# A change to a kernel

A Trainium2 kernel in raw Bass. Each change is traced through the code before it is run; then its result is given, and at the end why.

## The inputs

From the reference program:

~~~python
kernel_name = 'mk_seq_postln_d1_jaxref_r4_c45933'
_drawn_inputs = setup_inputs
def setup_inputs(seed: int=0):
    np.random.seed(seed)
    _w = jnp.asarray
    def _L0_attn_setup():
        import jax, jax.numpy as jnp
        import numpy as np
        K_FACTOR = 0.5
        key = jax.random.key(seed)
        k1, k2, k3, k4 = jax.random.split(key, 4)
        B, S, H, I = (1, 512, 1024, 2752)
        x = jax.random.normal(k1, (B, S, H), dtype=jnp.float32)
        w_gate = jax.random.normal(k2, (I, H), dtype=jnp.float32) * 0.02
        w_up = jax.random.normal(k3, (I, H), dtype=jnp.float32) * 0.02
        w_down = jax.random.normal(k4, (H, I), dtype=jnp.float32) * 0.02
        return {'x': x, 'w_gate': w_gate, 'w_up': w_up, 'w_down': w_down}
    _L0_attn_in = _L0_attn_setup()
    def _L0_ffn_setup():
        import jax, jax.numpy as jnp
        import numpy as np
        LORA_SCALING = 1.0 / 2.0
        def _qlora_linear(x, wq, A, B):
            w = jnp.tile(wq, (1, 4))
            base = x @ w.T
            lora = x @ A.T @ B.T
            return base + lora * LORA_SCALING
        key = jax.random.key(seed)
        ks = jax.random.split(key, 10)
        d, h, r = (1024, 2752, 2)
        return {'x': jax.random.normal(ks[0], (16, 1, d), dtype=jnp.float32), 'w1q': jax.random.normal(ks[1], (h, d // 4), dtype=jnp.float32) * 0.02, 'a1': jax.random.normal(ks[2], (r, d), dtype=jnp.float32) * 0.02, 'b1': jax.random.normal(ks[3], (h, r), dtype=jnp.float32) * 0.02, 'w3q': jax.random.normal(ks[4], (h, d // 4), dtype=jnp.float32) * 0.02, 'a3': jax.random.normal(ks[5], (r, d), dtype=jnp.float32) * 0.02, 'b3': jax.random.normal(ks[6], (h, r), dtype=jnp.float32) * 0.02, 'w2q': jax.random.normal(ks[7], (d, h // 4), dtype=jnp.float32) * 0.02, 'a2': jax.random.normal(ks[8], (r, h), dtype=jnp.float32) * 0.02, 'b2': jax.random.normal(ks[9], (d, r), dtype=jnp.float32) * 0.02}
    _L0_ffn_in = _L0_ffn_setup()
    _d = {'L0_attn_x': _L0_attn_in['x'], 'L0_attn_w_gate': _L0_attn_in['w_gate'], 'L0_attn_w_up': _L0_attn_in['w_up'], 'L0_attn_w_down': _L0_attn_in['w_down'], 'L0_ffn_w1q': _L0_ffn_in['w1q'], 'L0_ffn_a1': _L0_ffn_in['a1'], 'L0_ffn_b1': _L0_ffn_in['b1'], 'L0_ffn_w3q': _L0_ffn_in['w3q'], 'L0_ffn_a3': _L0_ffn_in['a3'], 'L0_ffn_b3': _L0_ffn_in['b3'], 'L0_ffn_w2q': _L0_ffn_in['w2q'], 'L0_ffn_a2': _L0_ffn_in['a2'], 'L0_ffn_b2': _L0_ffn_in['b2']}
    _x0 = _d['L0_attn_x']
    _d['L0_attn_x'] = jax.random.normal(jax.random.fold_in(jax.random.key(seed), 1), (2, 1024, 1024), dtype=_x0.dtype)
    del _x0
    return _d
def setup_inputs(seed=0):
    import zlib
    import numpy as np
    out = dict(_drawn_inputs(seed))
    spreads = {}
    factors = {'L0_ffn_a1': 8.0,
     'L0_ffn_b1': 8.0,
     'L0_ffn_a3': 8.0,
     'L0_ffn_b3': 8.0,
     'L0_ffn_a2': 8.0,
     'L0_ffn_b2': 8.0}
    for name, (base, spread) in spreads.items():
        noise = np.random.default_rng([zlib.crc32(name.encode()), seed]).standard_normal(out[name].shape)
        drawn = base * np.exp(spread * noise) if base else spread * noise
        out[name] = jnp.asarray(drawn.astype(out[name].dtype))
    for name, factor in factors.items():
        out[name] = (out[name] * factor).astype(out[name].dtype)
    return out
~~~

## The kernel

This version passes the check below. Parts that the changes do not touch are left out, as marked.

~~~python
from contextlib import ExitStack
import concourse.bass as bass
from concourse import mybir
F32 = mybir.dt.float32
F32R = mybir.dt.float32r
I8 = mybir.dt.int8
I16 = mybir.dt.int16
I32 = mybir.dt.int32
ALU = mybir.AluOpType
ACT = mybir.ActivationFunctionType
AX = mybir.AxisListType
RMAX = bass.bass_isa.ReduceOp.max
P = 128
TOK, H, I = 2048, 1024, 2752
TB = 512
NB = TOK // TB
NT = TB // P
KH = H // P
CW = 344
NJ = I // CW
KEEP_FROM = I // 2
NC = -(-I // P)
LASTC = I - (NC - 1) * P
# ... lines 24 to 32 stand in the diff
KQ = HQ // P
IQ = I // Q4
CQ = -(-IQ // P)
LASTQ = IQ - (CQ - 1) * P
R = 2
# ... lines 38 to 44 stand in the diff
    return P if c < CQ - 1 else LASTQ
class Steps:
    def __init__(self, eng, sem):
        self.eng, self.sem, self.base, self.n, self.outer = eng, sem, 0, 0, []
    def mark(self, ins):
        ins.then_inc(self.sem, 1)
        self.n += 1
        return self
    def done(self):
        self.eng.wait_ge(self.sem, self.base + self.n)
    def done_apart(self, passed):
        self.done()
        self.eng.sem_inc(passed, 1)
    def loop(self, i, per):
        self.outer.append((self.base, self.n))
        self.base, self.n = self.base + self.n + i * per, 0
    def end(self, per, count):
        assert self.n == per, (self.n, per)
        base, n = self.outer.pop()
        self.base, self.n = base, n + per * count
def program(nc, xT, xtok, wg, wu, wd, w13, w13t, w2, a13, a2, b1, b3, b2, out):
    x1 = nc.dram_tensor("x1", (NB, P, NT, H), F32, kind="Internal").ap()
    with ExitStack() as ctx:
        def sem(name):
            return ctx.enter_context(nc.semaphore(name))
# ... lines 70 to 74 left out
        at = {"next": start}
        def sb(name, shape, dt, size, offset=None):
            n = size
            for d in shape[1:]:
                n *= d
            o = at["next"] if offset is None else offset
            if offset is None:
                at["next"] = -(-(o + n) // 32) * 32
                assert at["next"] <= start + room, (name, at["next"] - start)
            at[name] = o
            return nc.alloc_sbuf_tensor_at(name, shape, dt, offset=o)
        v = sb("v", [P, NT, I], F32, 4)
        hTh = sb("hTh", [P, NC, TB], F32R, 4)
# ... lines 88 to 102 stand in the diff
        hc = sb("hc", [P, 2, NT], F32, 4)
        le = sb("le", [P, 2, NT], F32, 4)
        qa = sb("qa", [P, 2, NT], F32, 4)
        qb = sb("qb", [P, 2, NT], F32, 4)
# ... lines 107 to 113 stand in the diff
        bad = sb("bad", [P, 1], F32, 4)
        flag = sb("flag", [P, 1], F32, 4)
# ... lines 116 to 124 left out
        over = {"at": at["v"]}
# ... lines 126 to 132 left out
        w2h = put("w2h", [P, CQ, H], F32R)
# ... lines 134 to 136 left out
        a2raw = put("a2raw", [P, Q4, CQ, R], F32)
        a13s = put("a13s", [P, KH, 2 * R], F32)
        keep = put("keep", [P, 2], F32)
        t2s = put("t2s", [P, TB], F32R)
# ... lines 141 to 151 stand in the diff
        xsl = put("xsl", [P, KQ, TB], F32R)
        lg = put("lg", [P, TB], F32R)
        lu = put("lu", [P, TB], F32R)
        th = put("th", [P, TB], F32R)
# ... lines 156 to 163 left out
        over["at"] = over_bt
        braw = put("braw", [P, I + H], F32)
        over["at"] = at["wh"]
        hqh = put("hqh", [P, CQ, TB], F32R)
# ... lines 168 to 174 stand in the diff
        t_done, t_hi, t_lo = sem("t_done"), sem("t_hi"), sem("t_lo")
        d_done, d_evac = sem("d_done"), sem("d_evac")
        probe, signs = sem("probe"), sem("signs")
        bad_ready, flag_ready = sem("bad_ready"), sem("flag_ready")
        x_in, ve_ready, rstd_ready, nb_ready, norm_done, x1_out = (
            sem("x_in"), sem("ve_ready"), sem("rstd_ready"), sem("nb_ready"), sem("norm_done"), sem("x1_out"))
        xa_in = [sem(f"xa_in{i}") for i in range(2)]
        small_in, b_zero, b_in, b_ready, a_ready, keep_ready = (
            sem("small_in"), sem("b_zero"), sem("b_in"), sem("b_ready"), sem("a_ready"), sem("keep_ready"))
        l_fold = sem("l_fold")
        x1t_done, x1t_ready, t1_done, l_ready = sem("x1t_done"), sem("x1t_ready"), sem("t1_done"), sem("l_ready")
        gg_done, uu_done, s_done, h_done, f_done = (
            sem("gg_done"), sem("uu_done"), sem("s_done"), sem("h_done"), sem("f_done"))
# ... lines 188 to 201 stand in the diff
            return base - 4 + min(i, 2) + 1 if i < 4 else base + i - 4 + 1
        def free_u(i, base, first):
            if first or i >= 4:
                return base + i - 4 + 1
# ... lines 206 to 250 stand in the diff
                for c0, n in ((0, CQ - 1), (CQ - 1, 1)):
                    rows = rows_of(c0)
                    sp.dma_start(a2raw[0:rows, q, c0:c0 + n, :],
                                 a2[q * IQ + c0 * P:q * IQ + c0 * P + n * rows, :].rearrange("(c p) r -> p c r", p=rows))\
                        .then_inc(small_in, 16)
            sp.wait_ge(b_zero, 1)
            for g in range(3):
                for i, (src, c0) in enumerate(((b1, 0), (b3, 0), (b2, I), (b2, I))):
                    r0 = 32 * g + R * (i % 2)
                    sp.dma_start(braw[r0:r0 + R, c0:c0 + src.shape[1]], src).then_inc(b_in, 16)
            def load_xa(b):
                sp.wait_ge(x1_out, 16 * NT * (b + 1))
                for t in range(NT):
                    if t >= 2 or not (isinstance(b, int) and b == 0):
                        sp.wait_ge(x1t_done, NT * b + t - 1)
# ... lines 266 to 279 stand in the diff
                    pass
                else:
                    sp.wait_ge(out_done, 16 * NT * b)
                sp.dma_start(y[:, :, :], x1[bass.ds(b, 1), :, :, :].rearrange("o p t h -> (o p) t h"))\
                    .then_inc(y_in, 16)
            load_13(0, (0,))
            load_xa(0)
            load_13(0, range(1, CQ))
            load_y(0)
            with sp.Fori(1, NB) as b:
# ... lines 290 to 293 left out
            sp.wait_ge(out_done, 16 * NT * NB)
        @block.gpsimd
        def _(pool):
# ... lines 297 to 299 left out
                                    pattern=[[-1, P]], channel_multiplier=1).then_inc(consts, 1)
            nc.gpsimd.iota(iota8[:], pattern=[[1, 8]], base=0, channel_multiplier=0,
# ... lines 302 to 323 stand in the diff
                for d in range(4):
                    one(base + ND - 4 + d, d, P if d < 2 else LASTC)
            def flagged(b):
                pool.wait_ge(bad_ready, b + 1)
                pool.sem_inc(passed_pool, 1)
                nc.gpsimd.partition_all_reduce(flag[:, 0:1], bad[:, 0:1], P, RMAX).then_inc(flag_ready, 1)
# ... lines 330 to 351 stand in the diff
            nc.gpsimd.affine_select(out=keep[:, 0:1], in_=keep[:, 0:1], compare_op=ALU.is_ge, fill=0.0, base=R - 1,
                                    pattern=[[0, 1]], channel_multiplier=-1).then_inc(keep_ready, 1)
            nc.gpsimd.affine_select(out=keep[:, 1:2], in_=keep[:, 1:2], compare_op=ALU.is_ge, fill=0.0, base=-R,
                                    pattern=[[0, 1]], channel_multiplier=1).then_inc(keep_ready, 1)
            pool.wait_ge(pe_used, USED2)
            nc.gpsimd.memset(braw[0:LR, :], 0.0).then_inc(b_zero, 1)
            for i, z in enumerate((lg, lu, t2s)):
# ... lines 359 to 365 stand in the diff
                    pool.wait_ge(hh_done, STEPS * b + m + 1)
                    nc.gpsimd.tensor_tensor(h2l[0:rows, m % 2, :], h2[0:rows, m % 2, :],
                                            h2h[0:rows, m % 2, :].bitcast(F32), ALU.subtract).then_inc(hl_done, 1)
                def low_q(c):
                    rows = rows_of(c)
                    pool.wait_ge(qh_done, CQ * b + c + 1)
                    nc.gpsimd.tensor_tensor(hql[0:rows, c, :], fold[0:rows, :], hqh[0:rows, c, :].bitcast(F32),
                                            ALU.subtract).then_inc(ql_done, 1)
# ... lines 374 to 390 left out
            steps_2(NB - 1, True)
            inv_std(2 * NB - 1)
# ... lines 393 to 443 stand in the diff
                        for h in range(2):
                            st.done()
# ... lines 446 to 465 stand in the diff
                    act.wait_ge(t_done, NC * b + c + 1)
                    if c == 0:
                        act.wait_ge(x1_out, 16 * NT * b)
                    nc.scalar.copy(hTh[0:rows, c, :], banks[c % 8][0:rows, :]).then_inc(t_hi, 1)
            def norm(b1, n, dst, sent):
                act.wait_ge(nb_ready, n + 1)
                for t in range(NT):
                    nc.scalar.activation(y[:, t, :], y[:, t, :], ACT.Identity, scale=rstd[:, t:t + 1],
                                         bias=nbias[:, t:t + 1]).then_inc(norm_done, 1)
                for t in range(NT):
# ... lines 476 to 525 stand in the diff
                    act.wait_ge(t1_done, NT * b + t)
                    act.wait_ge(l_fold, NT * b + t)
                for i in range(2):
                    nc.scalar.copy(x1T[:, 4 * i:4 * i + 4, :].rearrange("p k t -> p (k t)"), banks[5 + i][:, :])\
                        .then_inc(x1t_ready, 1)
            def steps_2(b, last):
                def high_h(m):
# ... lines 533 to 536 left out
                    nc.scalar.copy(h2h[0:rows, m % 2, :], h2[0:rows, m % 2, :]).then_inc(hh_done, 1)
                def high_q(c):
                    rows = rows_of(c)
                    act.wait_ge(f_done, CQ * b + c + 1)
                    nc.scalar.copy(hqh[0:rows, c, :], fold[0:rows, :]).then_inc(qh_done, 1)
# ... lines 542 to 563 left out
            nc.scalar.mul(b13[0:LR, :], braw[0:LR, 0:I], LORA).then_inc(b_ready, 1)
            nc.scalar.mul(b2s[0:LR, :], braw[0:LR, I:I + H], LORA).then_inc(b_ready, 1)
# ... lines 566 to 573 left out
        def _(dve):
# ... lines 575 to 583 left out
            def take_gate(b):
                with dve.Fori(0, NJ // 2) as jj:
                    st.loop(jj, 16)
                    for q in range(2):
                        for t in range(NT):
                            dve.wait_ge(g_freed, 8 + 4 * NJ * b + 8 * jj + 4 * q + t + 1)
# ... lines 590 to 599 left out
            def count(b, r):
# ... lines 601 to 605 left out
                dve.wait_ge(signs, ROUNDS * b + r + 1)
# ... lines 607 to 612 left out
            def search(b):
# ... lines 614 to 620 left out
                for r in range(ROUNDS):
# ... lines 622 to 638 left out
                    step(V.tensor_tensor(qa[:, 0, :], qa[:, 0, :], qb[:, 1, :], ALU.mult))
# ... lines 640 to 648 stand in the diff
                        st.done_apart(passed_dve)
                        step(V.max(out=cand[:, 8 * c:8 * c + 8], in_=scr[:]))
                    st.done_apart(passed_dve)
                    step(V.max(out=top8[:], in_=cand[:]))
# ... lines 653 to 663 left out
                dve.sem_inc(passed_dve, 1)
# ... lines 665 to 667 left out
                with dve.Else():
                    dve.sem_inc(exact_s, EXACT)
# ... lines 670 to 760 left out
            def turned(b):
                for c in range(NC):
                    rows = P if c < NC - 1 else LASTC
                    dve.wait_ge(t_hi, NC * b + c + 1)
                    V.tensor_tensor(hTl[0:rows, c, :], banks[c % 8][0:rows, :], hTh[0:rows, c, :].bitcast(F32),
                                    ALU.subtract).then_inc(t_lo, 1)
# ... lines 767 to 775 left out
            with dve.Fori(1, NB) as b:
# ... lines 777 to 780 left out
                used = used_base(b, False)
# ... lines 782 to 820 left out
            def steps_2(b):
                for m in range(STEPS):
# ... lines 823 to 836 left out
                    elif q > 1:
                        st.done()
                        ins = V.tensor_tensor(fold[0:rows, :], fold[0:rows, :], h2[0:rows, m % 2, :], ALU.add)
                        if q == 3:
                            ins.then_inc(f_done, 1)
                            dve.wait_ge(f_done, CQ * b + c + 1)
# ... lines 843 to 864 left out
            V.scalar_tensor_tensor(out=b13[64:LR, :], in0=braw[64:LR, 0:I], scalar=LORA,
                                   in1=b13[64:LR, :].bitcast(F32), op0=ALU.mult, op1=ALU.subtract).then_inc(b_ready, 1)
            V.scalar_tensor_tensor(out=b2s[64:LR, :], in0=braw[64:LR, I:I + H], scalar=LORA,
                                   in1=b2s[64:LR, :].bitcast(F32), op0=ALU.mult, op1=ALU.subtract).then_inc(b_ready, 1)
# ... lines 869 to 888 left out
        def _(pe):
            pe.wait_ge(consts, 2)
            def three(dst, ah, al, bh, bl, start, stop):
# ... lines 892 to 902 stand in the diff
                                    if k == 0:
                                        pe.wait_ge(freed, 4 * NJ * b + 8 * jj + 4 * q + t + 1)
                                    tt = slice(t * P, (t + 1) * P)
                                    ins = three(banks[4 * q + t][:, 0:CW], xTh[:, k, tt], xTl[:, k, tt], wh[:, w],
                                                wl[:, w], k == 0, k == KH - 1)
                                    if k == KH - 1 and t < NT - 1:
                                        ins.then_inc(done, 1)
                            ins.then_inc(pe_used, 1)
            def down(b1, base):
                for c in range(NC):
                    rows = P if c < NC - 1 else LASTC
                    for n in range(2):
                        d = 2 * c + n
                        pe.wait_ge(lo_done, base + d + 1)
                        w = slice((d % 4) * 512, (d % 4 + 1) * 512)
                        for t in range(NT):
                            tt = slice(t * P, (t + 1) * P)
                            ins = three(banks[2 * t + n][:, :], hTh[0:rows, c, tt], hTl[0:rows, c, tt],
                                        wh[0:rows, w], wl[0:rows, w], c == 0, c == NC - 1)
                            if c == NC - 1 and t < NT - 1:
                                ins.then_inc(d_done, 1)
                        ins.then_inc(pe_used, 1)
            def turn(b):
                pe.wait_ge(u_freed, 8 + 4 * NJ * (b + 1))
                for c in range(NC):
                    rows = P if c < NC - 1 else LASTC
                    if c >= 8:
                        pe.wait_ge(t_lo, NC * b + c - 8 + 1)
                        pe.sem_inc(passed_pe, 1)
                    for t in range(NT):
# ... lines 933 to 956 stand in the diff
                    pe.wait_ge(x1t_ready, 2 * (NT * b + t))
                for k in range(KH):
# ... lines 959 to 961 left out
            def low_rank(b, t):
                pe.wait_ge(x1t_ready, 2 * (NT * b + t + 1))
                if t == 0:
                    pe.sem_inc(passed_pe, 1)
                for k in range(KH):
                    ins = nc.tensor.matmul(banks[7][0:2 * R, t * P:(t + 1) * P], a13s[:, k, :], x1T[:, k, :],
# ... lines 968 to 974 stand in the diff
                    rows = rows_of(c)
                    pe.wait_ge(hl_done, STEPS * b + m + 1)
                    pe.sem_inc(passed_pe, 1)
                    w = a2s[0:rows, q, c, :]
                    i1 = nc.tensor.matmul(banks[4][0:2 * R, :], w, h2h[0:rows, m % 2, :], start=m == 0, stop=False)
                    if frees:
                        i1.then_inc(pe_used, 4)
                    nc.tensor.matmul(banks[4][0:2 * R, :], w, h2l[0:rows, m % 2, :], start=False,
                                     stop=m == STEPS - 1).then_inc(t2_done, 1)
                for m in range(STEPS):
                    c, q = m // Q4, m % Q4
                    rows = rows_of(c)
                    if q == 0:
                        pe.wait_ge(lo_done, base + 4 * c + 4)
                        pe.sem_inc(passed_pe, 1)
                    for i, (low_x, done) in enumerate(((lg, gg_done), (lu, uu_done))):
                        dst = banks[2 * (m % 2) + i][0:rows, :]
                        if m >= 2:
                            pe.wait_ge((s_done, h_done)[i], STEPS * b + m - 1)
                            pe.sem_inc(passed_pe, 1)
# ... lines 995 to 998 left out
                        nc.tensor.matmul(dst, b13[0:LR, mm], low_x[0:LR, :], start=False, stop=True).then_inc(done, 1)
# ... lines 1000 to 1003 left out
            def down_2(b, t):
                if t == 0:
                    pe.wait_ge(ql_done, CQ * (b + 1))
                    pe.sem_inc(passed_pe, 1)
                elif t >= 2:
                    pe.wait_ge(e_evac, 2 * NT * b + 2 * (t - 1))
                    pe.sem_inc(passed_pe, 1)
                tt = slice(t * P, (t + 1) * P)
                for n in range(2):
                    dst, w = banks[2 * (t % 2) + n][:, :], slice(n * 512, (n + 1) * 512)
# ... lines 1014 to 1017 left out
                    if t == 0 and n == 0:
                        pe.wait_ge(t2_ready, b + 1)
                        pe.sem_inc(passed_pe, 1)
                    nc.tensor.matmul(dst, t2s[0:LR, tt], b2s[0:LR, w], start=False, stop=True).then_inc(e_done, 1)
# ... lines 1022 to 1024 left out
                turn_x(0, t)
                low_rank(0, t)
# ... lines 1027 to 1033 stand in the diff
                    turn_x(b + 1, t)
                    down_2(b, t)
# ... lines 1036 to 1039 left out
def kernel(L0_attn_x, L0_attn_w_gate, L0_attn_w_up, L0_attn_w_down, L0_ffn_w1q, L0_ffn_a1, L0_ffn_b1, L0_ffn_w3q,
# ... lines 1041 to 1045 left out
    xT = np.ascontiguousarray(x.reshape(NB, TB, KH, P).transpose(0, 3, 2, 1)).reshape(NB, P, KH * TB)
# ... lines 1047 to 1052 left out
    w13 = np.ascontiguousarray(full.transpose(2, 0, 4, 5, 1, 3)).reshape(CQ - 1, 2, KQ, P, Q4 * P)
    w13t = np.ascontiguousarray(w[:, :, (CQ - 1) * P:].transpose(0, 3, 4, 1, 2)).reshape(2, KQ, P, Q4 * LASTQ)
    a13 = np.concatenate([np.asarray(L0_ffn_a1), np.asarray(L0_ffn_a3)]).reshape(2 * R, KH, P)
    def turned(a):
        return np.ascontiguousarray(np.asarray(a).T)
# ... lines 1058 to 1067 left out
~~~

## The check

Each version is built for the chip and then run in the instruction-level simulator with its race detector on. The run must end, and the outputs must be finite and agree with the reference within bounds. A version can fail by a data race, a semaphore race, a deadlock, NaN or inf, wrong values, a read of memory that it has not written, or a refusal by the build. The simulator fills memory that was never written with NaN and refuses most reads of bytes that still belong to an earlier tile.

## Change 1, to the kernel above

~~~diff
--- before.py
+++ after.py
@@ -24,9 +24,7 @@
 ROUNDS = 6
 BIG = 1.0e30
 EPS = 1e-5
-NX, NG, ND, NU = KH, NJ * KH // 2, 2 * NC, NJ * KH // 2
-RAW0 = NX + NG + NU
-RAWB = NX + NG + ND + NU
+NG, ND, NU = NJ * KH // 2, 2 * NC, NJ * KH // 2
 USED0, USEDB = NG + NU, NG + ND + NU
 Q4 = 4
 HQ = H // Q4
@@ -38,7 +36,6 @@
 LORA = 0.5
 STEPS = CQ * Q4
 LR = 96
-RAW2 = RAW0 + RAWB * (NB - 1) + ND
 NW2, NW13 = 2 * CQ, 4 * CQ
 USED2 = USED0 + USEDB * (NB - 1) + ND
 def rows_of(c):
@@ -88,15 +85,16 @@
         hTl = sb("hTl", [P, NC, TB], F32R, 4)
         xTh = sb("xTh", [P, KH, TB], F32R, 4)
         xTl = sb("xTl", [P, KH, TB], F32R, 4)
-        raw = sb("raw", [P, 2, 2 * CW], F32, 4)
         wh = sb("wh", [P, 8 * CW], F32R, 4)
         wl = sb("wl", [P, 8 * CW], F32R, 4)
+        x_in_place = sb("x_in_place", [P, KH, TB], F32, 4, offset=at["xTl"])
+        w_in_place = sb("w_in_place", [P, 8 * CW], F32, 4, offset=at["wl"])
         sgn = sb("sgn", [P, NT, I], I8, 1)
         junkd = sb("junkd", [P, I], I8, 1)
         junka = sb("junka", [P, I // 2], I8, 1)
         ident = sb("ident", [P, P], F32, 4)
         y = sb("y", [P, NT, H], F32, 4, offset=at["hTh"])
-        scr = sb("scr", [P, I // 4], F32, 4, offset=at["junkd"])
+        scr = sb("scr", [P, I // 2], F32, 4)
         mags = sb("mags", [P, NT, NJ], F32, 4)
         tc = sb("tc", [P, 2, NT], F32, 4)
         lc = sb("lc", [P, 2, NT], F32, 4)
@@ -107,7 +105,7 @@
         negt = sb("negt", [P, NT], F32, 4)
         ssum = sb("ssum", [P, 2, 2], F32, 4)
         sadd = sb("sadd", [P, 2], F32, 4)
-        cand = sb("cand", [P, 32], F32, 4)
+        cand = sb("cand", [P, 16], F32, 4)
         top8 = sb("top8", [P, 8], F32, 4)
         pick = sb("pick", [P, 8], F32, 4)
         iota8 = sb("iota8", [P, 8], F32, 4)
@@ -141,11 +139,13 @@
         assert over["at"] <= at["hTh"]
         over["at"] = at["xTh"]
         w2l = put("w2l", [P, CQ, H], F32R)
+        w2_in_place = sb("w2_in_place", [P, CQ, H], F32, 4, offset=at["w2l"])
         xa = put("xa", [P, 2, H], F32)
-        assert over["at"] <= at["raw"]
+        assert over["at"] <= at["wh"]
         over["at"] = at["hTh"] + NT * H * 4
         w13h = put("w13h", [P, 8, 512], F32R)
         w13l = put("w13l", [P, 8, 512], F32R)
+        w13_in_place = sb("w13_in_place", [P, 8, 512], F32, 4, offset=at["w13l"])
         x1T = put("x1T", [P, KH, P], F32)
         xf = put("xf", [P, KQ, P], F32)
         xsh = put("xsh", [P, KQ, TB], F32R)
@@ -168,7 +168,11 @@
         hql = put("hql", [P, CQ, TB], F32R)
         assert over["at"] <= at["junkd"]
         banks = [bank(f"bank{i}") for i in range(8)]
-        raw_in = [sem(f"raw_in{i}") for i in range(2)]
+        raw_in = [sem(f"raw_in{i}") for i in range(4)]
+        x_raw = [sem(f"x_raw{i}") for i in range(KH)]
+        x_hi, x_lo = sem("x_hi"), sem("x_lo")
+        w2_raw = [sem(f"w2_raw{i}") for i in range(NW2)]
+        w2_hi, w2_lo = sem("w2_hi"), sem("w2_lo")
         hi_done, lo_done, pe_used = sem("hi_done"), sem("lo_done"), sem("pe_used")
         g_done, g_freed = sem("g_done"), sem("g_freed")
         u_done, u_freed = sem("u_done"), sem("u_freed")
@@ -188,14 +192,15 @@
         hh_done, hl_done, t2_done, t2_ready = sem("hh_done"), sem("hl_done"), sem("t2_done"), sem("t2_ready")
         qh_done, ql_done, e_done, e_evac, y_in, out_done = (
             sem("qh_done"), sem("ql_done"), sem("e_done"), sem("e_evac"), sem("y_in"), sem("out_done"))
-        passed_dve, passed_pool, passed_pe = sem("passed_dve"), sem("passed_pool"), sem("passed_pe")
+        passed_dve, passed_pool, passed_pe, passed_sp = (
+            sem("passed_dve"), sem("passed_pool"), sem("passed_pe"), sem("passed_sp"))
         exact_s = sem("exact_s")
         consts, dve_s, act_s, pool_s = sem("consts"), sem("dve_s"), sem("act_s"), sem("pool_s")
         block = ctx.enter_context(nc.Block())
-        def raw_base(b, first):
-            return 0 if first else RAW0 + RAWB * (b - 1)
         def used_base(b, first):
             return 0 if first else USED0 + USEDB * (b - 1)
+        def landed(base, i):
+            return 4 * base + 16 * (i // 4) + 16
         def free_g(i, b, first):
             return (used_base(b, first) + i - 4 + 1) if (i >= 4 or not first) else None
         def free_d(i, base):
@@ -206,45 +211,68 @@
             return base - 4 + min(i + 1, 3) + 1
         @block.sync
         def _(sp):
-            def load(n, slot, src, width):
-                if n is not None:
-                    sp.wait_ge(lo_done, n - 1)
-                sp.dma_start(raw[0:src.shape[0], slot, 0:width], src).then_inc(raw_in[slot], 16)
-            def load_x(b, base, first):
-                for k in range(NX):
-                    load(None if first and k < 2 else base + k, k % 2, xT[bass.ds(b, 1), :, k * TB:(k + 1) * TB]
-                         .rearrange("o p n -> (o p) n"), TB)
+            def load(slot, dst, src, free):
+                if free is not None:
+                    sp.wait_ge(pe_used, free)
+                    sp.sem_inc(passed_sp, 1)
+                sp.dma_start(dst, src).then_inc(raw_in[slot], 16)
+            def load_gu_piece(w, chunk, i, free):
+                c, s = i % 4 * 2 * CW, slice(i % 4 * 2 * CW, (i % 4 + 1) * 2 * CW)
+                load(i % 4, w_in_place[:, s],
+                     w[bass.ds(chunk, 1), :, c:c + 2 * CW].rearrange("o p n -> (o p) n"), free)
+            def load_head(b, base, first):
+                for i in range(4):
+                    for k in (2 * i, 2 * i + 1):
+                        if not first:
+                            sp.wait_ge(pe_used, base - 4 + i + 1)
+                            sp.sem_inc(passed_sp, 1)
+                        sp.dma_start(x_in_place[:, k, :], xT[bass.ds(b, 1), :, k * TB:(k + 1) * TB]
+                                     .rearrange("o p n -> (o p) n")).then_inc(x_raw[k], 16)
+                    load_gu_piece(wg, 0, i, None if first else base - 4 + i + 1)
             def load_gu(w, base):
-                with sp.Fori(0, NJ // 2) as jj:
-                    for i in range(8):
-                        c = (i % 4) * 2 * CW
-                        load(base + 8 * jj + i, i % 2,
-                             w[bass.ds(2 * jj + i // 4, 1), :, c:c + 2 * CW].rearrange("o p n -> (o p) n"), 2 * CW)
-            def load_d(base):
-                with sp.Fori(0, NC - 1) as c:
-                    for n in range(2):
-                        load(base + 2 * c + n, n, wd[bass.ds(c * P, P), n * 512:(n + 1) * 512], 512)
-                for n in range(2):
-                    load(base + 2 * (NC - 1) + n, n, wd[(NC - 1) * P:I, n * 512:(n + 1) * 512], 512)
+                with sp.Fori(0, NJ // 2 - 1) as jj:
+                    for i in range(4, 12):
+                        load_gu_piece(w, 2 * jj + i // 4, i, base + 8 * jj + i - 3)
+                for i in range(NG - 4, NG):
+                    load_gu_piece(w, NJ - 1, i, base + i - 3)
+            def load_u(base, first):
+                for i in range(4):
+                    load_gu_piece(wu, 0, i, free_u(i, base, first))
+                load_gu(wu, base)
+            def load_d(base, between=None):
+                def piece(c, d, free, rows=P):
+                    s = slice(d % 4 * 512, (d % 4 + 1) * 512)
+                    load(d % 4, w_in_place[0:rows, s], wd[bass.ds(c * P, rows), d % 2 * 512:(d % 2 + 1) * 512], free)
+                for d in range(4):
+                    piece(d // 2, d, free_d(d, base))
+                if between is not None:
+                    between()
+                with sp.Fori(1, ND // 4 - 1) as g:
+                    for d in range(4):
+                        piece(2 * g + d // 2, d, base + 4 * g + d - 3)
+                for d in range(ND - 4, ND):
+                    piece(d // 2, d, base + d - 3, P if d < ND - 2 else LASTC)
             def x_tiles(b1, used):
                 sp.wait_ge(pe_used, used)
                 sp.dma_start(y[:, :, :], xtok[bass.ds(b1, 1), :, :, :].rearrange("o p t h -> (o p) t h"))\
                     .then_inc(x_in, 16)
-            load_x(0, 0, True)
-            load_gu(wg, NX)
-            load_gu(wu, NX + NG)
+            load_head(0, 0, True)
+            load_gu(wg, 0)
+            load_u(NG, True)
             with sp.Fori(1, NB) as b:
-                base = raw_base(b, False)
-                load_x(b, base, False)
-                load_gu(wg, base + NX)
-                load_d(base + NX + NG)
-                x_tiles(b - 1, used_base(b, False) + NG + 16)
-                load_gu(wu, base + NX + NG + ND)
-            load_d(raw_base(NB, False))
+                base = used_base(b, False)
+                load_head(b, base, False)
+                load_gu(wg, base)
+                load_d(base + NG)
+                x_tiles(b - 1, base + NG + 16)
+                load_u(base + NG + ND, False)
+            def load_w2():
+                for d in range(NW2):
+                    rows = rows_of(d // 2)
+                    sp.dma_start(w2_in_place[0:rows, d // 2, (d % 2) * 512:(d % 2 + 1) * 512],
+                                 w2[d // 2 * P:d // 2 * P + rows, (d % 2) * 512:(d % 2 + 1) * 512]).then_inc(w2_raw[d], 16)
+            load_d(used_base(NB, False), load_w2)
             x_tiles(NB - 1, used_base(NB, False) + 16)
-            for d in range(NW2):
-                rows = rows_of(d // 2)
-                load(RAW2 + d, d % 2, w2[d // 2 * P:d // 2 * P + rows, (d % 2) * 512:(d % 2 + 1) * 512], 512)
             sp.wait_ge(t_done, NC * NB)
             sp.dma_start(a13s[:, :, :], a13).then_inc(small_in, 16)
             for q in range(Q4):
@@ -266,14 +294,20 @@
                     sp.dma_start(xa[:, t % 2, :], x1[bass.ds(b, 1), :, t, :].rearrange("o p h -> (o p) h"))\
                         .then_inc(xa_in[t % 2], 16)
             def load_13(b, chunks):
-                base = RAW2 + NW2 + NW13 * b
+                base = USED2 + NW13 * b
                 for c in chunks:
+                    first = isinstance(b, int) and b == 0
                     for i in range(4):
                         w, k = i // 2, i % 2
-                        if c < CQ - 1:
-                            load(base + 4 * c + i, i % 2, w13[c, w, k], 512)
+                        s, m = (c % 2) * 4 + i, Q4 * rows_of(c)
+                        if first and c < 2:
+                            sp.wait_ge(pe_used, USED2)
                         else:
-                            load(base + 4 * c + i, i % 2, w13t[w, k], Q4 * LASTQ)
+                            sp.wait_ge(pe_used, base + 4 * (c - 1))
+                        if not (first and c == 0):
+                            sp.wait_ge(hi_done, base + 4 * (c - 1) + i + 1)
+                        sp.dma_start(w13_in_place[:, s, 0:m], w13[c, w, k] if c < CQ - 1 else w13t[w, k])\
+                            .then_inc(raw_in[i], 16)
             def load_y(b):
                 sp.wait_ge(x1_out, 16 * NT * NB)
                 if isinstance(b, int) and b == 0:
@@ -302,22 +336,30 @@
                            allow_small_or_imprecise_dtypes=True).then_inc(consts, 1)
             nc.gpsimd.memset(mhalf[:], -0.5).then_inc(pool_s, 1)
             pool.wait_ge(pool_s, 2)
-            def low(n, slot, hi, lo, width, rows=P):
+            def less(hi, lo, landed, done):
+                nc.gpsimd.tensor_tensor(lo, landed, hi.bitcast(F32), ALU.subtract).then_inc(done, 1)
+            def low(n, hi, lo, landed):
                 pool.wait_ge(hi_done, n + 1)
-                nc.gpsimd.tensor_tensor(lo, raw[0:rows, slot, 0:width], hi.bitcast(F32), ALU.subtract)\
-                    .then_inc(lo_done, 1)
-            def low_x(base):
-                for k in range(NX):
-                    low(base + k, k % 2, xTh[:, k, :], xTl[:, k, :], TB)
-            def low_gu(base):
-                with pool.Fori(0, NJ // 2) as jj:
+                less(hi, lo, landed, lo_done)
+            def low_gu_piece(n, i):
+                s = slice((i % 4) * 2 * CW, (i % 4 + 1) * 2 * CW)
+                low(n, wh[:, s], wl[:, s], w_in_place[:, s])
+            def low_head(b, base):
+                for i in range(4):
+                    for k in (2 * i, 2 * i + 1):
+                        pool.wait_ge(x_hi, KH * b + k + 1)
+                        less(xTh[:, k, :], xTl[:, k, :], x_in_place[:, k, :], x_lo)
+                    low_gu_piece(base + i, i)
+            def low_gu(base, given=0):
+                for i in range(given, 8):
+                    low_gu_piece(base + i, i)
+                with pool.Fori(1, NJ // 2) as jj:
                     for i in range(8):
-                        s = slice((i % 4) * 2 * CW, (i % 4 + 1) * 2 * CW)
-                        low(base + 8 * jj + i, i % 2, wh[:, s], wl[:, s], 2 * CW)
+                        low_gu_piece(base + 8 * jj + i, i)
             def low_d(base):
                 def one(n, d, rows):
                     s = slice((d % 4) * 512, (d % 4 + 1) * 512)
-                    low(n, d % 2, wh[0:rows, s], wl[0:rows, s], 512, rows)
+                    low(n, wh[0:rows, s], wl[0:rows, s], w_in_place[0:rows, s])
                 with pool.Fori(0, NC // 2 - 1) as c:
                     for d in range(4):
                         one(base + 4 * c + d, d, P)
@@ -330,22 +372,27 @@
             def inv_std(b1):
                 pool.wait_ge(ve_ready, b1 + 1)
                 nc.gpsimd.tensor_tensor(rstd[:], ve[:], mhalf[:], ALU.pow).then_inc(rstd_ready, 1)
-            low_x(0)
-            low_gu(NX)
+            low_head(0, 0)
+            low_gu(0, 4)
+            for i in range(8):
+                low_gu_piece(NG + i, i)
             flagged(0)
-            low_gu(NX + NG)
+            with pool.Fori(1, NJ // 2) as jj:
+                for i in range(8):
+                    low_gu_piece(NG + 8 * jj + i, i)
             with pool.Fori(1, NB) as b:
-                base = raw_base(b, False)
-                low_x(base)
-                low_gu(base + NX)
-                low_d(base + NX + NG)
+                base = used_base(b, False)
+                low_head(b, base)
+                low_gu(base, 4)
+                low_d(base + NG)
                 flagged(b)
                 inv_std(b - 1)
-                low_gu(base + NX + NG + ND)
-            low_d(raw_base(NB, False))
+                low_gu(base + NG + ND)
+            low_d(used_base(NB, False))
             for d in range(NW2):
                 c, s, rows = d // 2, slice((d % 2) * 512, (d % 2 + 1) * 512), rows_of(d // 2)
-                low(RAW2 + d, d % 2, w2h[0:rows, c, s], w2l[0:rows, c, s], 512, rows)
+                pool.wait_ge(w2_hi, d + 1)
+                less(w2h[0:rows, c, s], w2l[0:rows, c, s], w2_in_place[0:rows, c, s], w2_lo)
             inv_std(NB - 1)
             nc.gpsimd.memset(keep[:], 1.0).then_inc(pool_s, 1)
             pool.wait_ge(pool_s, 3)
@@ -359,7 +406,7 @@
                 nc.gpsimd.memset(z[0:LR, :].bitcast(F32), 0.0).then_inc(keep_ready, 1)
             def low_13(b, c, i):
                 s, m = (c % 2) * 4 + i, Q4 * rows_of(c)
-                low(RAW2 + NW2 + NW13 * b + 4 * c + i, i % 2, w13h[:, s, 0:m], w13l[:, s, 0:m], m)
+                low(USED2 + NW13 * b + 4 * c + i, w13h[:, s, 0:m], w13l[:, s, 0:m], w13_in_place[:, s, 0:m])
             def steps_2(b, last):
                 def low_h(m):
                     rows = rows_of(m // Q4)
@@ -393,51 +440,43 @@
         @block.scalar
         def _(act):
             st = Steps(act, act_s)
-            def high(n, slot, hi, width, free, rows=P):
-                act.wait_ge(raw_in[slot], n[0])
-                if free is not None:
-                    act.wait_ge(pe_used, free)
-                nc.scalar.copy(hi, raw[0:rows, slot, 0:width]).then_inc(hi_done, 1)
-            def landed(base, i):
-                return [base * 8 + 16 * (i // 2) + 16]
-            def high_x(base, b, first):
-                for k in range(NX):
-                    free = None if first else used_base(b, False) - 4 + k // 2 + 1
-                    high(landed(base, k), k % 2, xTh[:, k, :], TB, free)
-            def high_gu(base, jbase, i, free):
+            def high(count, slot, hi, piece):
+                act.wait_ge(raw_in[slot], count)
+                nc.scalar.copy(hi, piece).then_inc(hi_done, 1)
+            def high_gu_piece(count, i):
                 s = slice((i % 4) * 2 * CW, (i % 4 + 1) * 2 * CW)
-                high(landed(base, i + jbase * 0), i % 2, wh[:, s], 2 * CW, free)
-            def high_d(base, d, used, rows=P):
+                high(count, i % 4, wh[:, s], w_in_place[:, s])
+            def high_d(base, d):
+                rows = P if d < ND - 2 else LASTC
                 s = slice((d % 4) * 512, (d % 4 + 1) * 512)
-                high(landed(base, d), d % 2, wh[0:(P if d < ND - 2 else LASTC), s], 512, free_d(d, used),
-                     P if d < ND - 2 else LASTC)
-            def evac(b, j, p, ubase):
+                high(landed(base, d), d % 4, wh[0:rows, s], w_in_place[0:rows, s])
+            def head(b, base):
+                for i in range(4):
+                    for k in (2 * i, 2 * i + 1):
+                        act.wait_ge(x_raw[k], 16 * b + 16)
+                        nc.scalar.copy(xTh[:, k, :], x_in_place[:, k, :]).then_inc(x_hi, 1)
+                    high_gu_piece(landed(base, i), i)
+            def evac(b, j, p, base):
                 for t in range(NT):
                     if t < NT - 1:
                         act.wait_ge(g_done, 3 * NJ * b + 3 * j + t + 1)
                     else:
-                        act.wait_ge(pe_used, ubase + 4 * j + 4)
+                        act.wait_ge(pe_used, base + 4 * j + 4)
                     nc.scalar.activation(v[:, t, bass.ds(j * CW, CW)], banks[4 * p + t][:, 0:CW], ACT.Silu)\
                         .then_inc(g_freed, 1)
-            def gate(b, base, ubase, first):
-                for i in range(4):
-                    high(landed(base, i), i % 2, wh[:, i * 2 * CW:(i + 1) * 2 * CW], 2 * CW,
-                         None if first else ubase - 4 + i + 1)
+            def gate(b, base, first):
                 if not first:
                     act.wait_ge(t_done, NC * b)
                 def ahead(jj, q):
-                    for i in range(4):
-                        n = 4 * (q + 1) + i
-                        high([base * 8 + 64 * jj + 16 * (n // 2) + 16], i % 2,
-                             wh[:, i * 2 * CW:(i + 1) * 2 * CW], 2 * CW, ubase + 8 * jj + n - 4 + 1)
+                    for i in range(4 * q + 4, 4 * q + 8):
+                        high_gu_piece(landed(base + 8 * jj, i), i)
                 with act.Fori(0, NJ // 2 - 1) as jj:
                     for q in range(2):
                         ahead(jj, q)
-                        evac(b, 2 * jj + q, q, ubase)
+                        evac(b, 2 * jj + q, q, base)
                 ahead(NJ // 2 - 1, 0)
-                evac(b, NJ - 2, 0, ubase)
-                return lambda: evac(b, NJ - 1, 1, ubase)
-            def search(b, pieces):
+                evac(b, NJ - 2, 0, base)
+            def search(b, piece):
                 for r in range(ROUNDS):
                     act.wait_ge(probe, ROUNDS * b + r + 1)
                     for t in (2, 3):
@@ -446,20 +485,17 @@
                             ins = nc.scalar.activation(junka[:, :], v[:, t, h * (I // 2):(h + 1) * (I // 2)], ACT.Sign,
                                                        bias=negt[:, t:t + 1], accum_out=ssum[:, t - 2, h:h + 1])
                             st.mark(ins)
+                            if t == 2 or h == 0:
+                                piece()
                     st.done()
                     act.sem_inc(signs, 1)
-                    pieces(r)
-            def up(base, ubase, first, lead):
-                for i in range(4):
-                    if i >= lead:
-                        high(landed(base, i), i % 2, wh[:, i * 2 * CW:(i + 1) * 2 * CW], 2 * CW,
-                             free_u(i, ubase, first))
-                for i in range(4, 8):
-                    high(landed(base, i), i % 2, wh[:, (i - 4) * 2 * CW:(i - 3) * 2 * CW], 2 * CW, ubase + i - 3)
+                    piece()
+            def up(base, given):
+                for i in range(given, 8):
+                    high_gu_piece(landed(base, i), i)
                 with act.Fori(1, NJ // 2) as jj:
                     for i in range(8):
-                        high([base * 8 + 64 * jj + 16 * (i // 2) + 16], i % 2,
-                             wh[:, (i % 4) * 2 * CW:(i % 4 + 1) * 2 * CW], 2 * CW, ubase + 8 * jj + i - 3)
+                        high_gu_piece(landed(base + 8 * jj, i), i)
             def turned(b):
                 for c in range(NC):
                     rows = P if c < NC - 1 else LASTC
@@ -476,50 +512,47 @@
                     act.wait_ge(norm_done, NT * n + t + 1)
                     act.dma_start(dst[bass.ds(b1, 1), :, t, :].rearrange("o p h -> (o p) h"), y[:, t, :])\
                         .then_inc(sent, 16)
-            high_x(0, 0, True)
-            tail = gate(0, NX, 0, True)
-            tail()
-            search(0, lambda r: None)
-            up(NX + NG, NG, True, 0)
+            head(0, 0)
+            gate(0, 0, True)
+            for i in range(4):
+                high_gu_piece(landed(NG, i), i)
+            evac(0, NJ - 1, 1, 0)
+            ahead_u = list(range(4, 8))
+            search(0, lambda: ahead_u and high_gu_piece(landed(NG, ahead_u[0]), ahead_u.pop(0)))
+            up(NG, 8)
+            def block_1(b, last):
+                base = used_base(b, False)
+                gate(b, base, False)
+                for d in range(4):
+                    high_d(base + NG, d)
+                evac(b, NJ - 1, 1, base)
+                ahead_d = list(range(4, ND))
+                search(b, lambda: high_d(base + NG, ahead_d.pop(0)))
+                for d in ahead_d:
+                    high_d(base + NG, d)
+                up(base + NG + ND, 0)
+                norm(b - 1, b - 1, x1, x1_out)
+                if not last:
+                    head(b + 1, base + USEDB)
+                turned(b)
+            head(1, USED0)
             turned(0)
-            with act.Fori(1, NB) as b:
-                base, used = raw_base(b, False), used_base(b, False)
+            with act.Fori(1, NB - 1) as b:
                 st.loop(b - 1, 4 * ROUNDS)
-                high_x(base, b, False)
-                tail = gate(b, base + NX, used, False)
-                dbase = base + NX + NG
-                for d in range(4):
-                    high_d(dbase, d, used + NG)
-                tail()
-                given = [4]
-                def pieces(r):
-                    for _ in range(5):
-                        high_d(dbase, given[0], used + NG)
-                        given[0] += 1
-                search(b, pieces)
-                while given[0] < ND:
-                    high_d(dbase, given[0], used + NG)
-                    given[0] += 1
-                up(base + NX + NG + ND, used + NG + ND, False, 0)
-                norm(b - 1, b - 1, x1, x1_out)
-                turned(b)
-                st.end(4 * ROUNDS, NB - 1)
+                block_1(b, False)
+                st.end(4 * ROUNDS, NB - 2)
+            block_1(NB - 1, True)
             for d in range(ND):
-                high_d(raw_base(NB, False), d, used_base(NB, False))
+                high_d(used_base(NB, False), d)
+            act.wait_ge(t_done, NC * NB)
             for d in range(NW2):
                 c, s, rows = d // 2, slice((d % 2) * 512, (d % 2 + 1) * 512), rows_of(d // 2)
-                if d == 0:
-                    act.wait_ge(t_done, NC * NB)
-                high([RAW2 * 8 + 16 * (d // 2) + 16], d % 2, w2h[0:rows, c, s], 512, None, rows)
+                act.wait_ge(w2_raw[d], 16)
+                nc.scalar.copy(w2h[0:rows, c, s], w2_in_place[0:rows, c, s]).then_inc(w2_hi, 1)
             norm(NB - 1, NB - 1, x1, x1_out)
             def high_13(b, c, i):
                 s, m = (c % 2) * 4 + i, Q4 * rows_of(c)
-                n = NW2 + NW13 * b + 4 * c + i
-                if isinstance(b, int) and b == 0 and c < 2:
-                    free = USED2
-                else:
-                    free = USED2 + NW13 * b + 4 * (c - 1)
-                high([RAW2 * 8 + (NW2 + NW13 * b + 4 * c) * 8 + 16 * (i // 2) + 16], i % 2, w13h[:, s, 0:m], m, free)
+                high(4 * (USED2 + NW13 * b) + 16 * (c + 1), i, w13h[:, s, 0:m], w13_in_place[:, s, 0:m])
             def turned_x(b, t):
                 act.wait_ge(x1t_done, NT * b + t + 1)
                 if not (isinstance(b, int) and b == 0 and t == 0):
@@ -640,9 +673,9 @@
                     st.done()
                     step(V.tensor_tensor(tc[:, 0, :], qa[:, 0, :], lc[:, 0, :], ALU.add))
                 step(V.tensor_scalar(qa[:, 0, :], hc[:, 1, :], -(KEEP_FROM + 1.0), None, ALU.add))
-                Q = I // 4
+                Q = I // 2
                 for t in range(NT):
-                    for c in range(4):
+                    for c in range(2):
                         st.done()
                         step(V.scalar_tensor_tensor(out=scr[:], in0=v[:, t, c * Q:(c + 1) * Q], scalar=hc[:, 0, t:t + 1],
                                                     in1=v[:, t, c * Q:(c + 1) * Q], op0=ALU.is_lt, op1=ALU.mult))
@@ -892,11 +925,18 @@
                 nc.tensor.matmul(dst, ah, bh, start=start, stop=False)
                 nc.tensor.matmul(dst, ah, bl, start=False, stop=False)
                 return nc.tensor.matmul(dst, al, bh, start=False, stop=stop)
-            def gate_up(b, base, xwait, done, freed):
-                with pe.Fori(0, NJ // 2) as jj:
-                    for q in range(2):
+            def gate_up(b, base, done, freed, takes_x=False):
+                chunks(b, base, 0, (0,), done, freed, takes_x)
+                chunks(b, base, 0, (1,), done, freed)
+                with pe.Fori(1, NJ // 2) as jj:
+                    chunks(b, base, jj, (0, 1), done, freed)
+            def chunks(b, base, jj, qs, done, freed, takes_x=False):
+                if True:
+                    for q in qs:
                         for i in range(4):
                             pe.wait_ge(lo_done, base + 8 * jj + 4 * q + i + 1)
+                            if takes_x:
+                                pe.wait_ge(x_lo, KH * b + 2 * i + 2)
                             for k in (2 * i, 2 * i + 1):
                                 w = slice(k * CW, (k + 1) * CW)
                                 for t in range(NT):
@@ -933,24 +973,24 @@
                         ins = nc.tensor.transpose(banks[c % 8][0:rows, t * P:(t + 1) * P],
                                                   v[:, t, c * P:c * P + rows], ident[:, :])
                     ins.then_inc(t_done, 1)
-            gate_up(0, NX, None, g_done, g_freed)
+            gate_up(0, 0, g_done, g_freed, True)
             pe.wait_ge(g_freed, 8 + 4 * NJ)
-            gate_up(0, NX + NG, None, u_done, u_freed)
+            gate_up(0, NG, u_done, u_freed)
             turn(0)
             with pe.Fori(1, NB) as b:
-                base = raw_base(b, False)
+                base = used_base(b, False)
                 pe.wait_ge(t_lo, NC * b)
                 pe.sem_inc(passed_pe, 1)
-                gate_up(b, base + NX, None, g_done, g_freed)
+                gate_up(b, base, g_done, g_freed, True)
                 pe.wait_ge(g_freed, 8 + 4 * NJ * (b + 1))
                 pe.sem_inc(passed_pe, 1)
-                down(b - 1, base + NX + NG)
+                down(b - 1, base + NG)
                 pe.wait_ge(d_evac, 8 * b)
                 pe.sem_inc(passed_pe, 1)
-                gate_up(b, base + NX + NG + ND, None, u_done, u_freed)
+                gate_up(b, base + NG + ND, u_done, u_freed)
                 turn(b)
             pe.wait_ge(t_lo, NC * NB)
-            down(NB - 1, raw_base(NB, False))
+            down(NB - 1, used_base(NB, False))
             def turn_x(b, t):
                 pe.wait_ge(xa_in[t % 2], 16 * (2 * b + t // 2 + 1))
                 if not (isinstance(b, int) and b == 0 and t == 0):
@@ -968,7 +1008,7 @@
                                            start=k == 0, stop=k == KH - 1)
                 ins.then_inc(t1_done, 1)
             def steps_2(b):
-                base = RAW2 + NW2 + NW13 * b
+                base = USED2 + NW13 * b
                 pe.wait_ge(l_ready, b + 1)
                 def low_h(m, frees):
                     c, q = m // Q4, m % Q4
@@ -1027,7 +1067,7 @@
             pe.wait_ge(b_ready, 4)
             pe.wait_ge(a_ready, 2 * Q4)
             pe.wait_ge(keep_ready, 5)
-            pe.wait_ge(lo_done, RAW2 + NW2)
+            pe.wait_ge(w2_lo, NW2)
             with pe.Fori(0, NB - 1) as b:
                 steps_2(b)
                 for t in range(NT):
~~~

### Trace

1. Hunks in order.
- Constants: RAW0, RAWB and RAW2 go; counts now run in USED numbers.
- Space: `raw` goes; `x_in_place` lies on `xTl`, `w_in_place` on `wl`, `w2_in_place` on `w2l`, `w13_in_place` on `w13l`; `scr` gets its own I//2 floats; `cand` is 16 wide.
- Semaphores: `raw_in` has 4 members; `x_raw`, `x_hi`, `x_lo`, `w2_raw`, `w2_hi`, `w2_lo` and `passed_sp` are new.
- Sync: loads wait on `pe_used` instead of `lo_done`; `load_w2` runs inside the last `load_d`; `load_13` waits on `pe_used` and `hi_done`.
- GpSimd: the subtraction is in place; x has its own counter.
- Scalar: copies wait for `raw_in`, `x_raw` or `w2_raw`; the x head moves before `turned`; pieces are interleaved in `search`.
- Vector: `scr` is filled in two halves. Tensor: bases change, and x is waited for by `x_lo`.

2. Numbers. NG=32, ND=44, NU=32, NB=4, USED0=64, USEDB=108, used_base(4)=388, USED2=432, NW2=12, NW13=24. All the bases divide by 4, so each slot has base/4 earlier loads and `4 * base` semaphore units. `landed(64, 0)` is 272: sixteen earlier loads plus this one. At USED2 a slot has 1728 units, and load_13 chunk 0 ends at 1744, which `high_13` asks for. The counts agree.

3. Space. `raw` was 2*688*4 = 5504 bytes and new `scr` is 1376*4 = 5504; `cand` gives back 64. w2l plus xa is 24576 + 8192 = 32768, exactly xTh plus xTl, so `over["at"] <= at["wh"]` holds. hqh plus hql is 24576 from `wh`, against 33024 to `junkd`. Two halves of 8 candidates fill `cand` to 16. Space closes.

4. Legality of the in-place subtraction: `less` reads the landed F32 bytes and writes the same bytes through the F32R name, element by element. Each Q7 core keeps to its own partitions. The copy into `wh` comes before it by `hi_done`, and the DMA comes before the copy by `raw_in`. No second pass reads these bytes as raw data.

5. Are x bytes free when the next block loads them? `sp.wait_ge(pe_used, base - 4 + i + 1)` for k=2i, 2i+1 counts the last up chunk through piece i, the reader of exactly those k. Act copies after `x_raw[k]`, and Tensor takes them after `x_lo` at `KH * b + 2 * i + 2`. This closes.

6. Are weight bytes free? A middle gate piece, jj=1, i=4, waits for base+9, the use of piece 8, which is the piece in the same region. For the d pieces (512 wide) over gate pieces (688 wide), `free_d` gives base-3, base-2, base-1, base-1. Region d=3 is columns 1536 to 2048, inside gate piece 2 (1376 to 2064), so base-1 is enough for the bytes. `free_u` gives base-2, base-1, base, base, also enough.

7. Is the same wait enough for the semaphore? Slot 3 of `raw_in` carries gate piece 31 and then d=3. At b=1 the base is 64. Gate piece 31 raises `raw_in[3]` to 384, and Act waits `landed(64 + 24, 7)` = 352+16+16 = 384. The down base is 96, and SP issues d=3 after `pe_used` >= 96-4+2+1 = 95. Use 96 is piece 31; use 95 is piece 30. So d=3 may be issued before piece 31 has been used.

8. Does another path order Act's wait for 384 before that DMA? Tensor's piece 30 needs `lo_done` for piece 30, hence `hi_done` for piece 30. Act issues that copy before it waits for piece 31. Tensor's chunk 7 also waits for `g_freed` up to 64+... in block terms the evacuations of chunk 5, which Act issues before `ahead(NJ // 2 - 1, 0)` and pieces 28 to 31. SP itself waits only on `pe_used` for d=0..3. Nothing orders it.

9. Consequence: the 16 increments of piece 31 and the 16 of d=3 can be in flight together on `raw_in[3]`, and either can take it to 384. The Trainium skill's DMA page says two DMAs in flight sharing a semaphore can satisfy a wait before the first has fully landed, and that completion is not FIFO. Old `load` waited for `lo_done` n-1, which covers the previous user of its slot; that order is gone. `load_13` does have the needed `hi_done` wait on its slot's previous load. The final `load_d(388)` repeats the fault with up piece 31.

10. `load_w2` after d=3. SP has seen `pe_used` >= 387, and use 388 is the last up piece, reading xTh and xTl at k=6,7. `w2_in_place` starts at xTh; its chunk 3 is bytes 12288 to 16383, exactly xTh k=6 and 7. DMAs 6 and 7 of w2 write it with no further wait. This is a data race as well, but it arises in the last block.

11. Deadlock. In `search(0)` up pieces 4 to 7 need up chunk 0 used. Tensor starts it after all gate evacuations, which Act issues before the search. GpSimd runs up pieces 0 to 7 before `flagged(0)`; Act supplies all of them before or during the search without needing the flag. In later blocks 24 `piece()` calls take d=4 to 27 of 40, and each waits for a down use that needs no later part of the search. `head(b + 1)` needs only up uses, which precede `turn`. No cycle appears in the printed lines.

12. Ranking. The shared `raw_in[3]` wait exists on every schedule as an unordered increment, first at block b=1. The w2 overwrite comes only after block 3's up phase. The forecast is a semaphore race reported on `raw_in[3]`, with the data race on xTh behind it.

Verdict before the run: it fails with a semaphore race (chance of passing: 5 in 100).

### Result

The version failed with a semaphore race.

~~~text
SemaphoreRace: SP (I-555) increments semaphore 103:raw_in3 from 384 to 400 and is not ordered after Activation (I-2461)'s wait for it >= 384, which can be met by SP (I-537) (incremented it to 384) and also by this update: on hardware the wait may pass after either.
~~~

## Trying a fix

Step 7 found this fault. SP I-555 is down piece d=3, taking `raw_in3` from 384 to 400; I-537 is gate piece 31, and Activation I-2461 waits for that piece. `free_d(3, base)` must require use `base`, which also supplies the order that step 10 finds missing for w2.

~~~diff
--- before.py
+++ after.py
@@ -205,5 +205,5 @@
             return (used_base(b, first) + i - 4 + 1) if (i >= 4 or not first) else None
         def free_d(i, base):
-            return base - 4 + min(i, 2) + 1 if i < 4 else base + i - 4 + 1
+            return base - 4 + min(i, 3) + 1 if i < 4 else base + i - 4 + 1
         def free_u(i, base, first):
             if first or i >= 4:
~~~

Piece d=3 now follows the use of the previous piece 3 of its slot, hence its `lo_done`, `hi_done` and Activation's wait. In the last block `pe_used` >= 388 also comes before `load_w2`, so xTh k=6,7 are free. No count or space changes. The last gate or up use needs no down data, so no cycle is visible. The risk left is in unprinted lines, such as whether `EXACT` follows the two-half `scr` loop. Chance of passing: 77 in 100.

The patched version passed the check.

The run confirms that the shared-slot race is gone and that the whole check passes; the patched version was not run on a chip. The patch cures the fault. It gives up issuing d=3, and in the last block w2, before use `base`. The w2 order was not tested alone. The word "must" is too strict for the semaphore: a wait on `hi_done` that covers the slot's previous load would order d=3 after Activation's wait, as `load_13` does. The w2 load would still need use `base`, for its bytes. "the previous piece 3 of its slot" is loose: at b=1 that load is gate piece 31, the slot's eighth of the phase.

## Why change 1 failed

For a wait for at least a count, an uncounted increment that could meet it in place of a counted one is safe only when it is ordered after the wait or after the increments that the wait counted. Here d=3 was ordered after neither.

`free_d` was right for bytes, because the fourth down piece lies inside gate piece 2. Before the change, `sp.wait_ge(lo_done, n - 1)` covered the slot's previous load. The change removed that wait. The `passed_sp` increments do not replace it. By the Trainium skill's DMA page, a later DMA's early engine completions can fill the count, so a chip could copy stale weights.

The trace in hindsight. Steps 7 to 9 decided it: waits of 95 against 96, which come from the code, and a count of 384, which the message shows. Step 12 is loose where it puts the w2 overwrite only after block 3's up phase: by step 10 it may come before that phase's last use, and that is what would make it a race. Step 6 lists `free_u` only for later blocks; with `first` it gives base-3, base-2, base-1, base, which is enough for equal-width pieces.

The second fault in step 10 is sound on paper but was not reported. The patched version lacks it, because `free_d(3, 388)` is now 388 and precedes `load_w2`. The failing run did not settle the deadlock doubt of step 11; the patched version ran to its end in the simulator.

To carry over. When a DMA's release wait moves from a consumer count of its own semaphore slot to the freeing of bytes, check that the new load's increments still come after the wait for the slot's previous load, or after that load's own increments. Where piece widths change, bytes can be free one piece before the semaphore is.
